# A change to a kernel

A Trainium2 kernel in Tile for eight cores. Each change is traced through the code before it is run; then its result is given, and at the end why.

## The kernel

This version passes the check below.

~~~python
import concourse.bass as bass
import concourse.tile as tile
from concourse import mybir
from concourse.libnrt import PhysicalAddress, get_dma_mask_from_physical, logical_to_physical_core_id
from concourse.masks import make_identity
BF = mybir.dt.bfloat16
F32 = mybir.dt.float32
F16 = mybir.dt.float16
ACT = mybir.ActivationFunctionType
ALU = mybir.AluOpType
AX = mybir.AxisListType
EPS = 1e-5
QD = (64, 64, 128)
def input_shard_spec():
    return {
        "x": ("core_a", ("core_b", "hbm"), None),
        "ctx_4096": ("core_a", ("core_b", "hbm"), None),
        "L0_attn_Wq": (("core_b", "hbm"), None, None),
        "L0_ffn_expert_w": (("core_b", "hbm"), None),
    }
def chip(arm):
    rank = arm.logical % 8
    phys = [logical_to_physical_core_id(arm.logical - rank + r, arm.node_id_4, trn_type="TRN2") for r in range(8)]
    return rank, arm.pa.phys, phys
def send(cc, arm, dst, src, sem, done):
    rank, me, phys = chip(arm)
    mask = get_dma_mask_from_physical(me, me)
    dsts = [bass.Dst(dst, write_sem=sem.sem)]
    for r in (rank ^ 2, rank ^ 3, rank ^ 1):
        pa = PhysicalAddress.from_phys(phys[r])
        assert get_dma_mask_from_physical(me, phys[r]) == mask
        dsts.append(bass.Dst(dst, rid=pa.rid, pnc=pa.pnc, write_sem=sem.sem))
    cc.remote_dma_fused([bass.RemoteDMATransfer(dma_engine_mask=mask, srcs=[src], dsts=dsts)], local_sem=done)
    return bin(mask).count("1")
def kernel(tc: tile.TileContext, ins: dict, outs: list) -> None:
    nc = tc.nc
    pid = nc.partition_id()
    with (
        nc.allow_low_precision("bf16 activations"),
        tc.sbuf_pool(name="w", bufs=1) as wp,
        tc.sbuf_pool(name="p", bufs=2) as pp,
        tc.psum_pool(name="ps", bufs=1) as ps,
    ):
        gath = wp.tile([128, 8, 2, 512], BF, name="gath")
        wqs = [wp.tile([128, 8, n], BF, name="wqs%d" % i) for i, n in enumerate(QD)]
        c16 = [wp.tile([128, 4, 1026], F16, name="c16_%d" % i) for i in range(2)]
        em = wp.tile([128, 4, 1024], BF, name="emall")
        order = (1, 2, 3, 4, 5, 6, 7)
        halves = {1: (7, 8), 2: (0, 1), 3: (2, 3)}
        o_d = outs[0].rearrange("b s n -> (b s) n")
        with tc.collective(replica_groups=[list(range(8))], shared_outs=[gath[:]] + [t[:] for t in wqs + c16 + [em]], sems=17) as cc:
            with tc.manual_schedule():
                fin = body(tc, nc, cc, ins, wp, pp, ps, wqs, c16, em)
            for arm in tc.SwitchCoreId([mybir.EngineType.Pool], n=256):
                rank, me, phys = chip(arm)
                cc.wait_inc(cc.sems[9], 16, block_collective=True)
                def put(to, slot, src, sem):
                    pa = PhysicalAddress.from_phys(phys[to])
                    mask = get_dma_mask_from_physical(me, phys[to])
                    cc.remote_dma(slot, src, remote_sem=cc.sems[sem], pid=pa.pnc, routing_id=pa.rid, dma_engine_mask=mask)
                def got(frm, slot, sem):
                    n = bin(get_dma_mask_from_physical(phys[frm], me)).count("1")
                    cc.wait_inc(cc.sems[sem], n, acquire=[slot])
                whole = {4: 4, 5: 5, 6: 15, 7: 6}
                if rank == 0:
                    for r in order:
                        if r in halves:
                            for h in (1, 0):
                                got(r, gath[:, r, h, :], halves[r][1 - h])
                        else:
                            got(5 if r == 7 else r, gath[:, r, :, :], whole[r])
                elif rank in halves:
                    for h in (1, 0):
                        put(0, gath[:, rank, h, :], fin[:, h], halves[rank][1 - h])
                elif rank == 7:
                    put(5, gath[:, 7, :, :], fin, 6)
                else:
                    put(0, gath[:, rank, :, :], fin, whole[rank])
                    if rank == 5:
                        got(7, gath[:, 7, :, :], 6)
                        put(0, gath[:, 7, :, :], gath[:, 7, :, :], 6)
        o_h = o_d.rearrange("t (h n) -> t h n", h=2)
        with tc.If(pid == 0):
            for r, n, h in ((0, 1, 1), (0, 1, 0), (1, 1, 1), (1, 1, 0), (2, 2, 1), (4, 1, None), (2, 1, 0), (5, 1, None), (3, 1, 0), (6, 1, None), (7, 1, None)):
                to = o_h[128 * r:128 * r + 128 * n].rearrange("(r p) h n -> p r h n", p=128)
                src = gath[:, r:r + n] if r else fin.rearrange("p (r h) n -> p r h n", r=1)
                if h is not None:
                    to, src = to[:, :, h, :], src[:, :, h, :]
                nc.sync.dma_start(out=to, in_=src)
def body(tc, nc, cc, ins, wp, pp, ps, wqs, c16, em_all):
    pe, dve, act, pool, sp = nc.tensor, nc.vector, nc.scalar, nc.gpsimd, nc.sync
    def W(shape, dt, name):
        return wp.tile(shape, dt, name=name)
    def small(n, name, dt=F32):
        return wp.tile([128, n], dt, name=name)
    def bank(tag, shape=(128, 512), dt=F32, name=None):
        return ps.tile(list(shape), dt, name=name or "ps_" + tag, tag=tag, bufs={"A": 2, "S": 2, "M": 2}.get(tag, 1))
    xs = W([128, 1024], BF, "xs")
    wq = W([128, 2, 1024], BF, "wq")
    wq_mine = [W([128, 2, n], BF, "wq_mine%d" % i) for i, n in enumerate(QD)]
    wk = W([128, 8, 256], BF, "wk")
    wv = W([128, 8, 256], BF, "wv")
    cx = W([128, 2, 1024], BF, "cx")
    cq = W([128, 2, 1026], F16, "cq")
    fc1 = W([128, 8, 512], BF, "fc1")
    gate = W([128, 8, 8], BF, "gate")
    up = W([128, 8, 2048], BF, "up")
    ew = W([128, 512], BF, "ew")
    down = W([128, 16, 1024], BF, "down")
    fc2 = W([128, 4, 1024], BF, "fc2")
    rows = W([128, 1536], BF, "rows")
    sc = W([128, 4], BF, "sc")
    warm = W([128, 128], BF, "warm")
    ident = W([128, 128], BF, "ident")
    make_identity(nc, ident[:])
    dve.memset(warm[:], 0.0)
    row0 = W([128, 128], BF, "row0")
    dve.memset(row0[:], 0.0)
    dve.memset(row0[0:1, :], 1.0)
    dve.memset(rows[:, 0:1536], 0.0)
    ident16 = W([128, 128], F16, "ident16")
    ones = W([128, 128], BF, "ones")
    pool.memset(ones[:], 1.0)
    eps = W([128, 1], F32, "eps")
    dve.memset(eps[:], EPS)
    dve.tensor_copy(ident16[:], ident[:])
    act.preload_act_table_set("natural_log_exp_and_others")
    for i, n in enumerate(("L0_xattn_x1_scale", "L0_xattn_x1_zp", "L0_xattn_x2_scale", "L0_xattn_x2_zp")):
        (act if i < 2 else pool).dma_start(out=sc[:, i:i + 1], in_=ins[n][:].partition_broadcast(128))
    def row(name, at, n):
        src = ins[name]
        src = src.rearrange("(o d) h -> o (d h)", o=1) if len(src.shape) == 2 else src.rearrange("(o n) -> o n", o=1)
        sp.dma_start(out=rows[0:1, at:at + n], in_=src)
    kt = lambda w: w.rearrange("(k p) n -> p k n", p=128)
    kv = lambda w: w.rearrange("(k p) d g -> p k (d g)", p=128)
    for i in range(2):
        sp.dma_start(out=wq[:, i, :], in_=kv(ins["L0_attn_Wq"])[:, i, :])
    sp.dma_start(out=xs[:], in_=ins["x"][0])
    for i in range(2):
        sp.dma_start(out=wk[:, 4 * i:4 * i + 4, :], in_=kv(ins["L0_attn_Wk"])[:, 4 * i:4 * i + 4, :])
    row("L0_attn_bk", 1024, 256)
    row("L0_attn_bq", 0, 1024)
    junk = bank("A", name="junk")
    for _ in range(20):
        pe.matmul(junk[:, 0:128], lhsT=warm[:], rhs=warm[:], start=True, stop=True)
    wq4 = [wq[:, i, :].rearrange("p (c r) -> p c r", r=4) for i in range(2)]
    wsum = [bank("S", (128, 2, 64), name="wsum"), bank("S", (128, 192), name="wsum")]
    for i in range(2):
        for r in range(4):
            pe.matmul(wsum[0][:, i, :], lhsT=ident[:], rhs=wq4[i][:, 0:64, r], start=(r == 0), stop=(r == 3))
        if i == 0:
            for _ in range(5):
                pe.matmul(junk[:, 0:128], lhsT=warm[:], rhs=warm[:], start=True, stop=True)
    act.copy(wq_mine[0][:], wsum[0][:])
    for r in range(4):
        pe.matmul(wsum[1][:], lhsT=ident[:], rhs=wq4[1][:, 64:256, r], start=(r == 0), stop=(r == 3))
    for i, c in ((1, 0), (2, 64)):
        n = QD[i]
        act.copy(wq_mine[i][:, 1, :], wsum[1][:, c:c + n])
        dve.tensor_reduce(wq_mine[i][:, 0, :], wq4[0][:, 64 + c:64 + c + n, :], axis=AX.X, op=ALU.add)
    dve.tensor_copy(wv[0:1, 0, 0:1], wq_mine[1][0:1, 1, 0:1])
    for arm in tc.SwitchCoreId([mybir.EngineType.Pool], n=256):
        rank = arm.logical % 8
        for i in range(3):
            slot = wqs[i][:, 2 * (rank % 4):2 * (rank % 4) + 2, :]
            n = send(cc, arm, slot, wq_mine[i][:], cc.sems[12 + i], cc.sems[9])
            cc.wait_inc(cc.sems[9], n, acquire_for_writing=[wq_mine[i][:]])
    for i in range(3):
        cc.wait_inc(cc.sems[12 + i], 64, acquire=[wqs[i][:]])
    def filler(n, tile_):
        for _ in range(n):
            pe.matmul(tile_, lhsT=warm[:], rhs=warm[:], start=True, stop=True)
    def transposed(src, dt, idn, name, evac):
        t = W([128, 8, 128], dt, "t_" + name)
        for h in range(2):
            tp = bank("TV"[h], (128, 4, 128), dt, "tp_" + name)
            for k in range(4):
                pe.transpose(tp[:, k, :], src[:, 512 * h + 128 * k:512 * h + 128 * k + 128], idn[:])
            evac(h, t[:, 4 * h:4 * h + 4, :], tp[:])
        return t
    def copy2(h, o, i):
        if h == 0:
            dve.tensor_copy(o, i)
        else:
            act.copy(o, i)
    xT = transposed(xs, BF, ident, "x", copy2)
    xr = small(256, "xr")
    xs4 = xs[:].rearrange("p (c r) -> p c r", r=4)
    dve.tensor_reduce(xr[:, 0:128], xs4[:, 0:128, :], axis=AX.X, op=ALU.add)
    pool.tensor_tensor(out=xr[:, 128:256], in0=xs4[:, 128:256, 0], in1=xs4[:, 128:256, 1], op=ALU.add)
    for r in (2, 3):
        pool.tensor_tensor(out=xr[:, 128:256], in0=xr[:, 128:256], in1=xs4[:, 128:256, r], op=ALU.add)
    scf = small(4, "scf")
    dve.tensor_copy(scf[:], sc[:])
    rs = small(4, "rs")
    dve.reciprocal(rs[:], scf[:])
    offs = small(4, "offs")
    dve.tensor_scalar(out=offs[:], in0=scf[:], scalar1=1024.0, scalar2=None, op0=ALU.add)
    noff = small(1, "noff")
    act.activation(noff[:], offs[:, 1:2], ACT.Copy, scale=-1.0)
    noff2 = small(1, "noff2")
    act.activation(noff2[:], offs[:, 3:4], ACT.Copy, scale=-1.0)
    lnrs = small(1, "lnrs")
    act.activation(lnrs[:], rs[:, 0:1], ACT.Ln)
    sp.dma_start(out=wv[:], in_=kv(ins["L0_attn_Wv"]))
    row("L0_attn_bv", 1280, 256)
    sp.dma_start(out=cx[:], in_=kt(ins["ctx_4096"][0]))
    sp.dma_start(out=ew[:], in_=ins["L0_ffn_expert_w"][:, :])
    sp.dma_start(out=fc2[:], in_=kt(ins["L0_ffn_fc2_w"]))
    bet = W([128, 1024], BF, "bet")
    sp.dma_start(out=bet[:], in_=ins["L0_ffn_ln_beta"][:].partition_broadcast(128))
    up_d = kt(ins["L0_ffn_up_w"])
    k_sb = W([128, 32, 8], BF, "k_sb")
    q_sb = W([128, 32, 8], BF, "q_sb")
    v_sb = W([128, 8, 32], BF, "v_sb")
    bq4 = rows[:, 0:1024].rearrange("p (c r) -> p r c", r=4)
    def kv_proj(w, b, tag):
        t = bank(tag, (128, 256), name="kv_ps")
        for k in range(8):
            pe.matmul(t[:], lhsT=xT[:, k, :], rhs=w[:, k, :], start=(k == 0), stop=False)
        pe.matmul(t[:], lhsT=row0[:], rhs=rows[:, b:b + 256], start=False, stop=True)
        return t
    filler(4, junk[:, 0:128])
    t = kv_proj(wk, 1024, "M")
    dve.tensor_copy(k_sb[:].rearrange("p e g -> p (e g)"), t[:])
    q_ps = [bank("A", (128, 64), name="q_ps"), bank("S", (128, 64), name="q_ps"), bank("S", (128, 128), name="q_ps")]
    parts = [slice(0, 64), slice(64, 128), slice(128, 256)]
    for i in range(3):
        for r in range(4):
            pe.matmul(q_ps[i][:], lhsT=row0[:], rhs=bq4[:, r, parts[i]], start=(r == 0), stop=False)
        for k in range(8):
            pe.matmul(q_ps[i][:], lhsT=xT[:, k, :], rhs=wqs[i][:, k, :], start=False, stop=(k == 7))
        act.copy(q_sb[:].rearrange("p d g -> p (d g)")[:, parts[i]], q_ps[i][:])
    s1 = small(5, "s1")
    s2 = small(5, "s2")
    sq = wk[:, 0:4, :].rearrange("p a b -> p (a b)")
    act.activation(sq, xs[:], ACT.Copy, scale=1 / 1024.0, accum_out=s1[:, 0:1])
    sx = small(1, "sx")
    act.activation(sq, xs[:], ACT.Square, scale=1 / 32.0, accum_out=sx[:])
    act.activation(s2[:, 0:1], sx[:], ACT.Identity, bias=eps[:])
    y1 = [bank("M", name="y1") for _ in range(2)]
    for h in range(2):
        pe.matmul(y1[h][:], lhsT=ident[:], rhs=xs[:, 512 * h:512 * h + 512], start=True, stop=True)
    DV = GV = 6
    p1s, ss, p2s, avs = {}, {}, {}, {}
    def P1(q, dv=DV):
        p1s[q] = p1 = pp.tile([128, 8, 32, 8], BF, name="p1", tag="p1", bufs=3)
        for eng, lo, hi in ((dve, 0, dv), (pool, dv, 8)):
            n = hi - lo
            eng.tensor_tensor(
                out=p1[:, lo:hi],
                in0=q_sb[:, 8 * q + lo:8 * q + hi, None, :].broadcast_to([128, n, 32, 8]),
                in1=k_sb[:, None, :, :].broadcast_to([128, n, 32, 8]),
                op=ALU.mult,
            )
    def S(q, mid=None):
        ss[q] = s = bank("S", (128, 8, 32), name="s")
        for g in range(8):
            if g == 4 and mid:
                mid()
            pe.matmul(s[:].rearrange("p d e -> p (d e)"), lhsT=ident[:], rhs=p1s[q][:, :, :, g].rearrange("p d e -> p (d e)"), start=(g == 0), stop=(g == 7))
    nms = {}
    def NM(q):
        nms[q] = nm = pp.tile([128, 8], BF, name="nm", tag="nm")
        dve.tensor_reduce(nm[:], ss[q][:], axis=AX.X, op=ALU.max, negate=True)
    def MX(q):
        s = ss[q]
        pe.matmul(s[:], lhsT=ident[:], rhs=nms[q][:, :, None].broadcast_to([128, 8, 32]), start=False, stop=True, skip_group_check=True)
    def EX(q):
        p2s[q] = p2 = pp.tile([128, 9, 8, 32], BF, name="p2", tag="p2", bufs=3)
        act.activation(p2[:, 8], ss[q][:], ACT.Exp, scale=float(1.0 / 32 ** 0.5))
    def P2(q, parts=1):
        p2 = p2s[q]
        w = 32 // parts
        for c in range(parts):
            es = slice(w * c, w * c + w)
            for eng, lo, hi in ((pool, GV, 8), (dve, 0, GV)):
                n = hi - lo
                eng.tensor_tensor(
                    out=p2[:, lo:hi, :, es],
                    in0=p2[:, 8:9, :, es].broadcast_to([128, n, 8, w]),
                    in1=v_sb[:, lo:hi, None, es].broadcast_to([128, n, 8, w]),
                    op=ALU.mult,
                )
    def AV(q, mid=None, at=12):
        avs[q] = av = bank("VT"[q % 2], (128, 8, 9), name="av")
        for e in range(32):
            if e == at and mid:
                mid()
            pe.matmul(av[:], lhsT=ident[:], rhs=p2s[q][:, :, :, e].rearrange("p g d -> p d g"), start=(e == 0), stop=(e == 31))
    ats = {}
    sa = small(4, "sa")
    def AT1(q):
        av = avs[q]
        rc = pp.tile([128, 8], F32, name="rc", tag="rc")
        dve.reciprocal(rc[:], av[:, :, 8])
        ats[q] = at = pp.tile([128, 8, 8], BF, name="at", tag="at")
        dve.scalar_tensor_tensor(
            out=at[:], in0=av[:, :, 0:8], scalar=1.0, in1=rc[:, :, None].broadcast_to([128, 8, 8]),
            op0=ALU.mult, op1=ALU.mult, accum_out=sa[:, q:q + 1],
        )
    def MO(q):
        at = ats[q]
        atf = at[:].rearrange("p d g -> p (d g)")
        wt = pp.tile([128, 64], F32, name="wt", tag="wt")
        dve.scalar_tensor_tensor(out=wt[:], in0=xr[:, 64 * q:64 * q + 64], scalar=0.5, in1=atf, op0=ALU.mult, op1=ALU.add)
        dve.scalar_tensor_tensor(out=s1[:, q + 1:q + 2], in0=sa[:, q:q + 1], scalar=4 / 1024.0, in1=s1[:, q:q + 1], op0=ALU.mult, op1=ALU.add)
        wj = pp.tile([128, 64], F32, name="wj", tag="wj")
        dve.tensor_tensor_reduce(
            out=wj[:], in0=atf, in1=wt[:], scale=4 / 1024.0, scalar=s2[:, q:q + 1],
            op0=ALU.mult, op1=ALU.add, accum_out=s2[:, q + 1:q + 2],
        )
    def AT2(q):
        at = ats[q]
        h, c = q // 2, 256 * (q % 2)
        pe.matmul(
            y1[h][:, c:c + 256], lhsT=ident[:],
            rhs=at[:].rearrange("p d g -> p (d g)")[:, :, None].broadcast_to([128, 64, 4]),
            start=False, stop=True, skip_group_check=True,
        )
    csum = small(2, "csum")
    def CC(k):
        dve.tensor_scalar(out=cx[:, k, :], in0=cx[:, k, :], scalar1=lo[:], scalar2=hi[:], op0=ALU.max, op1=ALU.min)
    def CA(k):
        act.activation(cq[:, k, 0:1024], cx[:, k, :], ACT.Identity, bias=offs[:, 3:4], scale=rs[:, 2:3], accum_out=csum[:, k:k + 1])
        act.activation(cq[:, k, 1024:1025], csum[:, k:k + 1], ACT.Identity, bias=noff2[:], scale=1.0 / 1024)
    def CS(k, then):
        for arm in tc.SwitchCoreId([mybir.EngineType.Pool], n=256):
            n = send(cc, arm, c16[k][:, arm.logical % 4, :], cq[:, k, :], cc.sems[10 + k], cc.sems[9])
            then()
            cc.wait_inc(cc.sems[9], n, acquire_for_writing=[cq[:, k, :]])
        cc.wait_inc(cc.sems[10 + k], 64, acquire=[c16[k][:]])
    def mx(q):
        if q not in nms:
            NM(q)
        MX(q)
        EX(q)
    P1(0, 7)
    lo = small(1, "lo")
    dve.scalar_tensor_tensor(out=lo[:], in0=scf[:, 3:4], scalar=-1.0, in1=scf[:, 2:3], op0=ALU.mult, op1=ALU.mult)
    hi = small(1, "hi")
    dve.scalar_tensor_tensor(out=hi[:], in0=scf[:, 2:3], scalar=255.0, in1=lo[:], op0=ALU.mult, op1=ALU.add)
    P1(1)
    S(0)
    P1(2)
    t = kv_proj(wv, 1280, "A")
    act.copy(v_sb[:], t[:].rearrange("p (e g) -> p g e", g=8))
    mx(0)
    CC(0)
    CC(1)
    dve.memset(cq[:, :, 1025:1026], 1.0)
    S(1)
    P2(0)
    CA(0)
    CS(0, lambda: pool.memset(fc1[0:1, 0, 0:1], 0.0))
    sp.dma_start(out=fc1[:], in_=kt(ins["L0_ffn_fc1_w"]))
    sp.dma_start(out=gate[:], in_=kt(ins["L0_ffn_gate_w"]))
    ewp = bank("A", (128, 4, 128), BF, name="ewp")
    def ew_transposed():
        for m in range(4):
            pe.transpose(ewp[:, m, :], ew[:, 128 * m:128 * m + 128], ident[:])
    def mid():
        ew_transposed()
        mx(1)
    S(2, mid=mid)
    P1(3)
    NM(2)
    AV(0)
    P2(1)
    CA(1)
    mx(2)
    AT1(0)
    S(3)
    CS(1, lambda: pool.memset(up[0:1, 0, 0:1], 0.0))
    for c in range(4):
        sp.dma_start(out=up[:, :, 512 * c:512 * c + 512], in_=up_d[:, :, 512 * c:512 * c + 512])
    gam = W([128, 1024], BF, "gam")
    sp.dma_start(out=gam[:], in_=ins["L0_ffn_ln_gamma"][:].partition_broadcast(128))
    ewT = wq[:, 1, 0:512].rearrange("p (m k) -> p m k", m=4)
    act.copy(ewT, ewp[:])
    P2(2)
    AV(1, mid=lambda: mx(3), at=26)
    AT2(0)
    s12 = small(1, "s12")
    dve.tensor_tensor(out=s12[:], in0=scf[:, 0:1], in1=scf[:, 2:3], op=ALU.mult)
    ns12 = small(1, "ns12")
    dve.tensor_scalar(out=ns12[:], in0=s12[:], scalar1=-1.0, scalar2=None, op0=ALU.mult)
    MO(0)
    ns12z = small(1, "ns12z")
    dve.tensor_tensor(out=ns12z[:], in0=ns12[:], in1=offs[:, 3:4], op=ALU.mult)
    AT1(1)
    P2(3)
    AV(2, mid=lambda: AT2(1), at=20)
    y01 = W([128, 512], F32, "y01")
    act.copy(y01[:], y1[0][:])
    AT1(2)
    MO(1)
    MO(2)
    AV(3, mid=lambda: AT2(2), at=26)
    AT1(3)
    MO(3)
    emp = [bank("A", name="emp") for _ in range(2)]
    def em_mm(h, ms):
        for m in ms:
            pe.matmul(emp[h][:], lhsT=ewT[:, m, :], rhs=fc2[:, m, 512 * h:512 * h + 512], start=(m == 0), stop=(m == 3))
    em_mm(0, range(3))
    AT2(3)
    em_mm(0, (3,))
    em_mm(1, range(4))
    junk = bank("V", name="junk2")
    filler(6, junk[:, 0:128])
    def ln_rstd(var, bias, name):
        l = small(1, name + "_l")
        act.activation(l[:], var, ACT.Ln, bias=bias)
        r = small(1, name + "_r")
        act.activation(r[:], l[:], ACT.Exp, scale=-0.5)
        return r
    mean1 = s1[:, 4:5]
    mm = small(1, "mm")
    act.activation(mm[:], sa[:, 3:4], ACT.Square, bias=s1[:, 3:4], scale=4 / 1024.0)
    l1 = small(1, "l1")
    act.activation(l1[:], mm[:], ACT.Ln, bias=s2[:, 4:5], scale=-1.0)
    qa = small(1, "qa")
    act.activation(qa[:], l1[:], ACT.Exp, scale=-0.5, bias=lnrs[:])
    qb = small(1, "qb")
    dve.scalar_tensor_tensor(out=qb[:], in0=mean1, scalar=qa[:], in1=offs[:, 1:2], op0=ALU.mult, op1=ALU.subtract, reverse1=True)
    q1 = W([128, 1024], F16, "q1")
    def qclamp(cs):
        z = q1[:, cs]
        dve.tensor_scalar(out=z, in0=z, scalar1=1024.0, scalar2=1279.0, op0=ALU.max, op1=ALU.min)
    qt = [slice(256 * c, 256 * c + 256) for c in range(4)]
    q1T = W([128, 8, 128], F16, "q1T")
    qtp = [bank(t, (128, 2, 128), F16, "tp_q1") for t in "SVST"]
    def qtr(c):
        for j in range(2):
            pe.transpose(qtp[c][:, j, :], q1[:, 256 * c + 128 * j:256 * c + 128 * j + 128], ident16[:])
    def qevac(c):
        to, frm = q1T[:, 2 * c:2 * c + 2, :], qtp[c][:]
        if c % 2:
            dve.tensor_scalar(out=to, in0=frm, scalar1=offs[:, 1:2], scalar2=None, op0=ALU.subtract)
        else:
            act.activation(to, frm, ACT.Identity, bias=noff[:])
    for c in (2, 3):
        act.activation(q1[:, qt[c]], y1[1][:, 256 * c - 512:256 * c - 256], ACT.Identity, bias=qb[:], scale=qa[:])
    for c, eng in ((0, dve), (1, pool)):
        eng.tensor_scalar(out=q1[:, qt[c]], in0=y01[:, qt[c]], scalar1=qa[:], scalar2=qb[:], op0=ALU.mult, op1=ALU.add)
    for c in range(4):
        qclamp(qt[c])
        qtr(c)
    for c in range(4):
        qevac(c)
    em_mine = wq[:, 0, :]
    for h in range(2):
        act.copy(em_mine[:, 512 * h:512 * h + 512], emp[h][:])
    for arm in tc.SwitchCoreId([mybir.EngineType.Pool], n=256):
        send(cc, arm, em_all[:, arm.logical % 4, :], em_mine, cc.sems[16], cc.sems[9])
        pool.memset(down[0:1, 0, 0:1], 0.0)
        pool.memset(down[0:1, 0, 512:513], 0.0)
    cc.wait_inc(cc.sems[16], 64, acquire=[em_all[:]])
    dn_d = kt(ins["L0_ffn_down_w"])
    for c in range(2):
        sp.dma_start(out=down[:, 8 * c:8 * c + 8, 0:512], in_=dn_d[:, 8 * c:8 * c + 8, 0:512])
    for n in (512, 768):
        sp.dma_start(out=down[:, :, n:n + 256], in_=dn_d[:, :, n:n + 256])
    x1n = fc2[:, 2, :]
    xa = small(1, "xa")
    dve.tensor_tensor(out=xa[:], in0=qa[:], in1=scf[:, 0:1], op=ALU.mult)
    xo = small(1, "xo")
    dve.tensor_scalar(out=xo[:], in0=mean1, scalar1=xa[:], scalar2=-1.0, op0=ALU.mult, op1=ALU.mult)
    o = [bank("S", name="o0"), bank("S", (128, 256), name="o1"), bank("A", (128, 256), name="o2")]
    ocols = [slice(0, 512), slice(512, 768), slice(768, 1024)]
    x2 = wk[:, 0:4, :].rearrange("p a b -> p (a b)")
    x2T = W([128, 8, 128], BF, "x2T")
    def xmm(i, ks):
        for k in ks:
            pe.matmul(o[i][:], lhsT=q1T[:, k, :], rhs=c16[k % 2][:, k // 2, ocols[i]], start=(k == 0), stop=(k == 7))
    def xout(i):
        dve.scalar_tensor_tensor(out=x2[:, ocols[i]], in0=o[i][:], scalar=s12[:], in1=x1n[:, ocols[i]], op0=ALU.mult, op1=ALU.add)
    om = bank("V", (128, 2), name="om")
    tps = [bank(t, (128, 4, 128), BF, "tp_x2") for t in "TV"]
    def tpx(ks):
        for k in ks:
            pe.transpose(tps[k // 4][:, k % 4, :], x2[:, 128 * k:128 * k + 128], ident[:])
    def tevac(eng, a, b):
        t = tps[a // 4][:, a % 4:a % 4 + b - a, :]
        (act.copy if eng is act else dve.tensor_copy)(x2T[:, a:b, :], t)
    xmm(0, range(2))
    for k in range(8):
        pe.matmul(om[:], lhsT=q1T[:, k, :], rhs=c16[k % 2][:, k // 2, 1024:1026], start=(k == 0), stop=(k == 7))
    xmm(0, range(2, 8))
    xmm(1, range(8))
    xp = small(1, "xp")
    dve.tensor_scalar(out=xp[:], in0=om[:, 0:1], scalar1=ns12[:], scalar2=xo[:], op0=ALU.mult, op1=ALU.add)
    xq = small(1, "xq")
    dve.scalar_tensor_tensor(out=xq[:], in0=om[:, 1:2], scalar=ns12z[:], in1=xp[:], op0=ALU.mult, op1=ALU.add)
    act.activation(x1n[:, 0:512], y1[0][:], ACT.Identity, bias=xq[:], scale=xa[:])
    dve.tensor_scalar(out=x1n[:, 512:1024], in0=y1[1][:], scalar1=xa[:], scalar2=xq[:], op0=ALU.mult, op1=ALU.add)
    st2 = W([128, 2, 6], F32, "st2")
    lat = bank("A", (128, 4, 128), name="lat")
    def fc1_mm(ks):
        for m in range(4):
            for k in ks:
                pe.matmul(
                    lat[:, m, :], lhsT=fc1[:, k, 128 * m:128 * m + 128], rhs=x2T[:, k, :],
                    start=(m == 0 and k == 0), stop=(k == 7), skip_group_check=True,
                )
    xout(0)
    tpx(range(4))
    tevac(act, 0, 4)
    xmm(2, range(8))
    xout(1)
    tpx((4, 5))
    tevac(act, 4, 6)
    fc1_mm(range(4))
    xout(2)
    tpx((6, 7))
    tevac(dve, 6, 8)
    fc1_mm((4, 5))
    fc1_mm((6, 7))
    for h in range(2):
        dve.bn_stats(st2[:, h, :], x2[:, 512 * h:512 * h + 512])
    mv2 = small(2, "mv2")
    dve.bn_aggr(mv2[:], st2[:].rearrange("p a b -> p (a b)"))
    ve2 = small(1, "ve2")
    dve.tensor_scalar(out=ve2[:], in0=mv2[:, 1:2], scalar1=EPS, scalar2=None, op0=ALU.add)
    eps3 = small(1, "eps3")
    dve.tensor_scalar(out=eps3[:], in0=ve2[:], scalar1=ve2[:], scalar2=EPS, op0=ALU.mult, op1=ALU.mult)
    lg = bank("T", (128, 8), name="lg")
    for k in range(8):
        pe.matmul(lg[:], lhsT=x2T[:, k, :], rhs=gate[:, k, :], start=(k == 0), stop=(k == 7))
    rstd2 = ln_rstd(ve2[:], 0.0, "ln2")
    top = small(8, "top")
    dve.max(top[:], lg[:])
    rw = small(1, "rw")
    dve.tensor_tensor(out=rw[:], in0=top[:, 0:1], in1=top[:, 1:2], op=ALU.add)
    drw = W([128, 128], BF, "drw")
    dve.tensor_scalar(out=drw[:], in0=ident[:], scalar1=rw[:], scalar2=None, op0=ALU.mult)
    hT = fc2[:, 0:2, :].rearrange("p a (b n) -> p (a b) n", n=128)
    def up_chunk(c):
        hp = bank("S", (128, 4, 128), name="hp")
        for j in range(4):
            m = 4 * c + j
            for k in range(8):
                pe.matmul(hp[:, j, :], lhsT=up[:, k, 128 * m:128 * m + 128], rhs=x2T[:, k, :], start=(k == 0), stop=(k == 7))
        rT = pp.tile([128, 4, 128], BF, name="rT", tag="rT")
        act.activation(rT[:], hp[:], ACT.Relu)
        dve.tensor_tensor(out=hT[:, 4 * c:4 * c + 4, :], in0=rT[:], in1=rT[:], op=ALU.mult)
    up_chunk(0)
    rwb = bank("A", (128, 128), name="rwb")
    pe.matmul(rwb[:], lhsT=ones[:], rhs=drw[:], start=True, stop=True)
    rwb_sb = W([128, 128], F32, "rwb_sb")
    act.copy(rwb_sb[:], rwb[:])
    eT = W([128, 4, 128], BF, "eT")
    dve.tensor_tensor(out=eT[:], in0=lat[:], in1=rwb_sb[:, None, :].broadcast_to([128, 4, 128]), op=ALU.mult)
    xb = wk[:, 4:8, :].rearrange("p a b -> p (a b)")
    act.activation(xb, x2, ACT.Copy, scale=rstd2[:])
    up_chunk(1)
    pool.tensor_tensor(out=xb, in0=xb, in1=bet[:], op=ALU.add)
    up_chunk(2)
    up_chunk(3)
    nident = W([128, 128], BF, "nident")
    dve.tensor_scalar(out=nident[:], in0=ident[:], scalar1=-1.0, scalar2=None, op0=ALU.mult)
    fg = wv[:, 0:4, :].rearrange("p a b -> p (a b)")
    djunk = xT[:].rearrange("p a b -> p (a b)")
    ajunk = xs
    cols = [slice(0, 512), slice(512, 768), slice(768, 896), slice(896, 1024)]
    last, head = cols[3], slice(0, 896)
    N = 1024.0
    def dots(out, a, b, scale, init=0.0, junk=None):
        dve.tensor_tensor_reduce(out=junk, in0=a, in1=b, scale=scale, scalar=init, op0=ALU.mult, op1=ALU.add, accum_out=out)
    stx = W([128, 2, 6], F32, "stx")
    for h in range(2):
        dve.bn_stats(stx[:, h, :], xb[:, 512 * h:512 * h + 512])
    mvx = small(2, "mvx")
    dve.bn_aggr(mvx[:], stx[:].rearrange("p a b -> p (a b)"))
    vxe = small(1, "vxe")
    dve.tensor_scalar(out=vxe[:], in0=mvx[:, 1:2], scalar1=EPS, scalar2=None, op0=ALU.add)
    xc = x2
    dve.tensor_scalar(out=xc, in0=xb, scalar1=mvx[:, 0:1], scalar2=None, op0=ALU.subtract)
    su = W([128, 3, 3], F32, "su")
    uu = small(3, "uu")
    sg = small(2, "sg")
    gg = small(1, "gg")
    act.activation(ajunk[:, head], gam[:, head], ACT.Copy, scale=-1.0, accum_out=sg[:, 0:1])
    act.activation(ajunk[:, head], gam[:, head], ACT.Square, scale=1 / 32.0, accum_out=gg[:])
    dots(sg[:, 1:2], xc[:, head], gam[:, head], -2 / N, junk=djunk[:, head])
    f = [bank("M", name="f0"), bank("M", (128, 256), name="f1"), bank("A", (128, 128), name="f2"), bank("T", (128, 128), name="f3")]
    st3 = W([128, 4, 6], F32, "st3")
    for i in range(4):
        c = cols[i]
        for m in range(16):
            pe.matmul(f[i][:], lhsT=hT[:, m, :], rhs=down[:, m, c], start=(m == 0), stop=False)
        for k in range(4):
            pe.matmul(f[i][:], lhsT=eT[:, k, :], rhs=em_all[:, k, c], start=False, stop=(k == 3))
        if i < 3:
            before = lambda j: su[:, i - 1, j:j + 1] if i else 0.0
            dots(su[:, i, 0:1], f[i][:], gam[:, c], 1.0, before(0), fg[:, c])
            dve.bn_stats(st3[:, i, :], f[i][:])
            act.activation(ajunk[:, c], fg[:, c], ACT.Square, scale=1 / 32.0, accum_out=uu[:, i:i + 1])
            dots(su[:, i, 1:2], fg[:, c], xc[:, c], 2 / N, before(1), djunk[:, c])
            n = c.stop - c.start
            at = (c.start + 512) % 1024
            dots(su[:, i, 2:3], fg[:, c], gam[:, c], -2 / N, before(2), djunk[:, at:at + n])
    uu3 = small(1, "uu3")
    dve.tensor_reduce(uu3[:], uu[:], axis=AX.X, op=ALU.add)
    dve.bn_stats(st3[:, 3, :], f[3][:])
    mv3 = small(2, "mv3")
    dve.bn_aggr(mv3[:], st3[:].rearrange("p a b -> p (a b)"))
    m3 = mv3[:, 0:1]
    ycols = [slice(512, 896), last, slice(0, 384), slice(384, 512)]
    y3 = [bank(b, (128, c.stop - c.start), name="y3") for b, c in zip("SVSM", ycols)]
    for i in (0, 2, 3):
        pe.matmul(y3[i][:], lhsT=ident[:], rhs=fg[:, ycols[i]], start=True, stop=False)
    l3 = small(1, "l3")
    act.activation(l3[:], mv3[:, 1:2], ACT.Ln, bias=eps3[:])
    dm = W([128, 128], BF, "dm")
    pool.tensor_scalar(out=dm[:], in0=ident[:], scalar1=m3, scalar2=-1.0, op0=ALU.mult, op1=ALU.mult)
    for i in (0, 2, 3):
        pe.matmul(y3[i][:], lhsT=dm[:], rhs=gam[:, ycols[i]], start=False, stop=False)
    se = small(1, "se")
    dve.scalar_tensor_tensor(out=fg[:, last], in0=f[3][:], scalar=m3, in1=gam[:, last], op0=ALU.subtract, op1=ALU.mult, accum_out=se[:])
    s3 = W([128, 1], BF, "s3")
    act.activation(s3[:], l3[:], ACT.Exp, scale=0.5)
    ee1 = small(1, "ee1")
    act.activation(ajunk[:, last], fg[:, last], ACT.Square, scale=1 / 32.0, accum_out=ee1[:])
    n = small(2, "n")
    dve.scalar_tensor_tensor(out=n[:], in0=sg[:], scalar=m3, in1=su[:, 2, 0:2], op0=ALU.mult, op1=ALU.add)
    t = small(1, "t")
    pool.tensor_scalar(out=t[:], in0=gg[:], scalar1=m3, scalar2=su[:, 2, 2:3], op0=ALU.mult, op1=ALU.add)
    ee0 = small(1, "ee0")
    pool.tensor_scalar(out=ee0[:], in0=t[:], scalar1=m3, scalar2=uu3[:], op0=ALU.mult, op1=ALU.add)
    pe.matmul(y3[1][:], lhsT=ident[:], rhs=fg[:, last], start=True, stop=False)
    m4 = small(1, "m4")
    dve.tensor_scalar(out=m4[:], in0=n[:, 0:1], scalar1=se[:], scalar2=1 / N, op0=ALU.add, op1=ALU.mult)
    xi = small(1, "xi")
    dve.scalar_tensor_tensor(out=xi[:], in0=s3[:], scalar=vxe[:], in1=n[:, 1:2], op0=ALU.mult, op1=ALU.add)
    dr = W([128, 128], BF, "dr")
    dve.tensor_scalar(out=dr[:], in0=ident[:], scalar1=s3[:], scalar2=None, op0=ALU.mult)
    xe = small(1, "xe")
    dots(xe[:], fg[:, last], xc[:, last], 2 / N, xi[:], djunk[:, 0:128])
    for i in range(4):
        pe.matmul(y3[i][:], lhsT=dr[:], rhs=xc[:, ycols[i]], start=False, stop=True)
    ve = small(1, "ve")
    dve.scalar_tensor_tensor(out=ve[:], in0=m4[:], scalar=m4[:], in1=ee0[:], op0=ALU.mult, op1=ALU.subtract, reverse1=True)
    v4 = small(1, "v4")
    dve.scalar_tensor_tensor(out=v4[:], in0=s3[:], scalar=xe[:], in1=ve[:], op0=ALU.mult, op1=ALU.add)
    rstd4 = ln_rstd(v4[:], ee1[:], "ln4")
    nmr4 = small(1, "nmr4")
    dve.tensor_scalar(out=nmr4[:], in0=m4[:], scalar1=rstd4[:], scalar2=-1.0, op0=ALU.mult, op1=ALU.mult)
    fin = W([128, 1024], BF, "fin")
    for i in range(4):
        c = ycols[i]
        if i in (0, 3):
            dve.tensor_scalar(out=fin[:, c], in0=y3[i][:], scalar1=m4[:], scalar2=rstd4[:], op0=ALU.subtract, op1=ALU.mult)
        else:
            act.activation(fin[:, c], y3[i][:], ACT.Identity, bias=nmr4[:], scale=rstd4[:])
    return fin[:].rearrange("p (h n) -> p h n", h=2)
~~~

## The check

Each version is built for the chip and then run in the instruction-level simulator with its race detector on. The run must end, and the outputs must be finite and agree with the reference within bounds. A version can fail by a data race, a semaphore race, a deadlock, NaN or inf, wrong values, a read of memory that it has not written, or a refusal by the build. The simulator fills memory that was never written with NaN and refuses most reads of bytes that still belong to an earlier tile. Tile gives a tile its slot at its first write; tiles of one tag take their slots in the order in which the code first writes them, while other ready work may be reordered; a deadlock over slots is found when the kernel is built.

## Change 1, to the kernel above

~~~diff
--- before.py
+++ after.py
@@ -10,12 +10,13 @@
 ALU = mybir.AluOpType
 AX = mybir.AxisListType
 EPS = 1e-5
-QD = (64, 64, 128)
+QD = (128, 128)
 def input_shard_spec():
     return {
         "x": ("core_a", ("core_b", "hbm"), None),
         "ctx_4096": ("core_a", ("core_b", "hbm"), None),
         "L0_attn_Wq": (("core_b", "hbm"), None, None),
+        "L0_attn_Wk": (("core_b", "hbm"), None, None),
         "L0_ffn_expert_w": (("core_b", "hbm"), None),
     }
 def chip(arm):
@@ -43,14 +44,15 @@
     ):
         gath = wp.tile([128, 8, 2, 512], BF, name="gath")
         wqs = [wp.tile([128, 8, n], BF, name="wqs%d" % i) for i, n in enumerate(QD)]
+        wk = wp.tile([128, 8, 256], BF, name="wk")
         c16 = [wp.tile([128, 4, 1026], F16, name="c16_%d" % i) for i in range(2)]
         em = wp.tile([128, 4, 1024], BF, name="emall")
         order = (1, 2, 3, 4, 5, 6, 7)
         halves = {1: (7, 8), 2: (0, 1), 3: (2, 3)}
         o_d = outs[0].rearrange("b s n -> (b s) n")
-        with tc.collective(replica_groups=[list(range(8))], shared_outs=[gath[:]] + [t[:] for t in wqs + c16 + [em]], sems=17) as cc:
+        with tc.collective(replica_groups=[list(range(8))], shared_outs=[gath[:]] + [t[:] for t in wqs + c16 + [em, wk]], sems=17) as cc:
             with tc.manual_schedule():
-                fin = body(tc, nc, cc, ins, wp, pp, ps, wqs, c16, em)
+                fin = body(tc, nc, cc, ins, wp, pp, ps, wqs, wk, c16, em)
             for arm in tc.SwitchCoreId([mybir.EngineType.Pool], n=256):
                 rank, me, phys = chip(arm)
                 cc.wait_inc(cc.sems[9], 16, block_collective=True)
@@ -87,7 +89,7 @@
                 if h is not None:
                     to, src = to[:, :, h, :], src[:, :, h, :]
                 nc.sync.dma_start(out=to, in_=src)
-def body(tc, nc, cc, ins, wp, pp, ps, wqs, c16, em_all):
+def body(tc, nc, cc, ins, wp, pp, ps, wqs, wk, c16, em_all):
     pe, dve, act, pool, sp = nc.tensor, nc.vector, nc.scalar, nc.gpsimd, nc.sync
     def W(shape, dt, name):
         return wp.tile(shape, dt, name=name)
@@ -98,7 +100,6 @@
     xs = W([128, 1024], BF, "xs")
     wq = W([128, 2, 1024], BF, "wq")
     wq_mine = [W([128, 2, n], BF, "wq_mine%d" % i) for i, n in enumerate(QD)]
-    wk = W([128, 8, 256], BF, "wk")
     wv = W([128, 8, 256], BF, "wv")
     cx = W([128, 2, 1024], BF, "cx")
     cq = W([128, 2, 1026], F16, "cq")
@@ -108,6 +109,7 @@
     ew = W([128, 512], BF, "ew")
     down = W([128, 16, 1024], BF, "down")
     fc2 = W([128, 4, 1024], BF, "fc2")
+    wk_mine = W([128, 2, 256], BF, "wk_mine")
     rows = W([128, 1536], BF, "rows")
     sc = W([128, 4], BF, "sc")
     warm = W([128, 128], BF, "warm")
@@ -117,6 +119,9 @@
     row0 = W([128, 128], BF, "row0")
     dve.memset(row0[:], 0.0)
     dve.memset(row0[0:1, :], 1.0)
+    row4 = W([128, 128], BF, "row4")
+    dve.memset(row4[:], 0.0)
+    dve.memset(row4[0:4, :], 1.0)
     dve.memset(rows[:, 0:1536], 0.0)
     ident16 = W([128, 128], F16, "ident16")
     ones = W([128, 128], BF, "ones")
@@ -133,57 +138,52 @@
         sp.dma_start(out=rows[0:1, at:at + n], in_=src)
     kt = lambda w: w.rearrange("(k p) n -> p k n", p=128)
     kv = lambda w: w.rearrange("(k p) d g -> p k (d g)", p=128)
-    for i in range(2):
-        sp.dma_start(out=wq[:, i, :], in_=kv(ins["L0_attn_Wq"])[:, i, :])
+    wq_d = kv(ins["L0_attn_Wq"])
+    wqh = [slice(0, 512), slice(512, 1024)]
+    sp.dma_start(out=wk_mine[:], in_=kv(ins["L0_attn_Wk"]))
+    sp.dma_start(out=wq[:, :, wqh[0]], in_=wq_d[:, :, wqh[0]])
     sp.dma_start(out=xs[:], in_=ins["x"][0])
-    for i in range(2):
-        sp.dma_start(out=wk[:, 4 * i:4 * i + 4, :], in_=kv(ins["L0_attn_Wk"])[:, 4 * i:4 * i + 4, :])
     row("L0_attn_bk", 1024, 256)
-    row("L0_attn_bq", 0, 1024)
-    junk = bank("A", name="junk")
-    for _ in range(20):
-        pe.matmul(junk[:, 0:128], lhsT=warm[:], rhs=warm[:], start=True, stop=True)
-    wq4 = [wq[:, i, :].rearrange("p (c r) -> p c r", r=4) for i in range(2)]
-    wsum = [bank("S", (128, 2, 64), name="wsum"), bank("S", (128, 192), name="wsum")]
-    for i in range(2):
-        for r in range(4):
-            pe.matmul(wsum[0][:, i, :], lhsT=ident[:], rhs=wq4[i][:, 0:64, r], start=(r == 0), stop=(r == 3))
-        if i == 0:
-            for _ in range(5):
-                pe.matmul(junk[:, 0:128], lhsT=warm[:], rhs=warm[:], start=True, stop=True)
-    act.copy(wq_mine[0][:], wsum[0][:])
+    bq_d = ins["L0_attn_bq"].rearrange("(o d) h -> o (d h)", o=1)
     for r in range(4):
-        pe.matmul(wsum[1][:], lhsT=ident[:], rhs=wq4[1][:, 64:256, r], start=(r == 0), stop=(r == 3))
-    for i, c in ((1, 0), (2, 64)):
-        n = QD[i]
-        act.copy(wq_mine[i][:, 1, :], wsum[1][:, c:c + n])
-        dve.tensor_reduce(wq_mine[i][:, 0, :], wq4[0][:, 64 + c:64 + c + n, :], axis=AX.X, op=ALU.add)
-    dve.tensor_copy(wv[0:1, 0, 0:1], wq_mine[1][0:1, 1, 0:1])
+        sp.dma_start(out=rows[r:r + 1, 0:1024 - r], in_=bq_d[:, r:1024])
     for arm in tc.SwitchCoreId([mybir.EngineType.Pool], n=256):
         rank = arm.logical % 8
-        for i in range(3):
-            slot = wqs[i][:, 2 * (rank % 4):2 * (rank % 4) + 2, :]
-            n = send(cc, arm, slot, wq_mine[i][:], cc.sems[12 + i], cc.sems[9])
-            cc.wait_inc(cc.sems[9], n, acquire_for_writing=[wq_mine[i][:]])
-    for i in range(3):
-        cc.wait_inc(cc.sems[12 + i], 64, acquire=[wqs[i][:]])
+        n = send(cc, arm, wk[:, 2 * (rank % 4):2 * (rank % 4) + 2, :], wk_mine[:], cc.sems[14], cc.sems[9])
+        pool.memset(wq[0:1, 0, 512:513], 0.0)
+        cc.wait_inc(cc.sems[9], n, acquire_for_writing=[wk_mine[:]])
+    sp.dma_start(out=wq[:, :, wqh[1]], in_=wq_d[:, :, wqh[1]])
+    sp.dma_start(out=wv[:], in_=kv(ins["L0_attn_Wv"]))
+    row("L0_attn_bv", 1280, 256)
+    cc.wait_inc(cc.sems[14], 64, acquire=[wk[:]])
+    junk = bank("A", name="junk")
     def filler(n, tile_):
         for _ in range(n):
             pe.matmul(tile_, lhsT=warm[:], rhs=warm[:], start=True, stop=True)
-    def transposed(src, dt, idn, name, evac):
-        t = W([128, 8, 128], dt, "t_" + name)
-        for h in range(2):
-            tp = bank("TV"[h], (128, 4, 128), dt, "tp_" + name)
-            for k in range(4):
-                pe.transpose(tp[:, k, :], src[:, 512 * h + 128 * k:512 * h + 128 * k + 128], idn[:])
-            evac(h, t[:, 4 * h:4 * h + 4, :], tp[:])
-        return t
-    def copy2(h, o, i):
-        if h == 0:
-            dve.tensor_copy(o, i)
-        else:
-            act.copy(o, i)
-    xT = transposed(xs, BF, ident, "x", copy2)
+    def wq_sum(i):
+        t = bank("S", (128, 2, 128), name="wsum")
+        w4 = wq[:, :, wqh[i]].rearrange("p a (c r) -> p a c r", r=4)
+        for r in range(4):
+            pe.matmul(t[:], lhsT=ident[:], rhs=w4[:, :, :, r], start=(r == 0), stop=(r == 3))
+        act.copy(wq_mine[i][:], t[:])
+    def wq_send(i, then):
+        for arm in tc.SwitchCoreId([mybir.EngineType.Pool], n=256):
+            rank = arm.logical % 8
+            n = send(cc, arm, wqs[i][:, 2 * (rank % 4):2 * (rank % 4) + 2, :], wq_mine[i][:], cc.sems[12 + i], cc.sems[9])
+            then()
+            cc.wait_inc(cc.sems[9], n, acquire_for_writing=[wq_mine[i][:]])
+        cc.wait_inc(cc.sems[12 + i], 64, acquire=[wqs[i][:]])
+    filler(22, junk[:, 0:128])
+    wq_sum(0)
+    wq_send(0, lambda: None)
+    filler(6, junk[:, 0:128])
+    xT = W([128, 8, 128], BF, "t_x")
+    for c, b in enumerate("TVMM"):
+        tp = bank(b, (128, 2, 128), BF, "tp_x")
+        for k in range(2):
+            pe.transpose(tp[:, k, :], xs[:, 256 * c + 128 * k:256 * c + 128 * k + 128], ident[:])
+        (act.copy if c % 2 else dve.tensor_copy)(xT[:, 2 * c:2 * c + 2, :], tp[:])
+    filler(6, junk[:, 0:128])
     xr = small(256, "xr")
     xs4 = xs[:].rearrange("p (c r) -> p c r", r=4)
     dve.tensor_reduce(xr[:, 0:128], xs4[:, 0:128, :], axis=AX.X, op=ALU.add)
@@ -202,35 +202,28 @@
     act.activation(noff2[:], offs[:, 3:4], ACT.Copy, scale=-1.0)
     lnrs = small(1, "lnrs")
     act.activation(lnrs[:], rs[:, 0:1], ACT.Ln)
-    sp.dma_start(out=wv[:], in_=kv(ins["L0_attn_Wv"]))
-    row("L0_attn_bv", 1280, 256)
-    sp.dma_start(out=cx[:], in_=kt(ins["ctx_4096"][0]))
-    sp.dma_start(out=ew[:], in_=ins["L0_ffn_expert_w"][:, :])
-    sp.dma_start(out=fc2[:], in_=kt(ins["L0_ffn_fc2_w"]))
-    bet = W([128, 1024], BF, "bet")
-    sp.dma_start(out=bet[:], in_=ins["L0_ffn_ln_beta"][:].partition_broadcast(128))
     up_d = kt(ins["L0_ffn_up_w"])
     k_sb = W([128, 32, 8], BF, "k_sb")
     q_sb = W([128, 32, 8], BF, "q_sb")
     v_sb = W([128, 8, 32], BF, "v_sb")
-    bq4 = rows[:, 0:1024].rearrange("p (c r) -> p r c", r=4)
+    bq4 = rows[:, 0:1024].rearrange("p (c r) -> p r c", r=4)[:, 0, :]
     def kv_proj(w, b, tag):
         t = bank(tag, (128, 256), name="kv_ps")
         for k in range(8):
             pe.matmul(t[:], lhsT=xT[:, k, :], rhs=w[:, k, :], start=(k == 0), stop=False)
         pe.matmul(t[:], lhsT=row0[:], rhs=rows[:, b:b + 256], start=False, stop=True)
         return t
-    filler(4, junk[:, 0:128])
-    t = kv_proj(wk, 1024, "M")
+    t = kv_proj(wk, 1024, "A")
     dve.tensor_copy(k_sb[:].rearrange("p e g -> p (e g)"), t[:])
-    q_ps = [bank("A", (128, 64), name="q_ps"), bank("S", (128, 64), name="q_ps"), bank("S", (128, 128), name="q_ps")]
-    parts = [slice(0, 64), slice(64, 128), slice(128, 256)]
-    for i in range(3):
-        for r in range(4):
-            pe.matmul(q_ps[i][:], lhsT=row0[:], rhs=bq4[:, r, parts[i]], start=(r == 0), stop=False)
+    def q_proj(tag, lo, hi):
+        t = bank(tag, (128, hi - lo), name="q_ps")
+        pe.matmul(t[:], lhsT=row4[:], rhs=bq4[:, lo:hi], start=True, stop=False)
         for k in range(8):
-            pe.matmul(q_ps[i][:], lhsT=xT[:, k, :], rhs=wqs[i][:, k, :], start=False, stop=(k == 7))
-        act.copy(q_sb[:].rearrange("p d g -> p (d g)")[:, parts[i]], q_ps[i][:])
+            pe.matmul(t[:], lhsT=xT[:, k, :], rhs=wqs[lo // 128][:, k, lo % 128:lo % 128 + hi - lo], start=False, stop=(k == 7))
+        act.copy(q_sb[:].rearrange("p d g -> p (d g)")[:, lo:hi], t[:])
+    q_proj("A", 0, 64)
+    q_proj("S", 64, 128)
+    wq_sum(1)
     s1 = small(5, "s1")
     s2 = small(5, "s2")
     sq = wk[:, 0:4, :].rearrange("p a b -> p (a b)")
@@ -336,16 +329,23 @@
         MX(q)
         EX(q)
     P1(0, 7)
+    wq_send(1, lambda: pool.memset(cx[0:1, 0, 0:1], 0.0))
+    sp.dma_start(out=cx[:], in_=kt(ins["ctx_4096"][0]))
+    sp.dma_start(out=ew[:], in_=ins["L0_ffn_expert_w"][:, :])
+    sp.dma_start(out=fc2[:], in_=kt(ins["L0_ffn_fc2_w"]))
+    bet = W([128, 1024], BF, "bet")
+    sp.dma_start(out=bet[:], in_=ins["L0_ffn_ln_beta"][:].partition_broadcast(128))
     lo = small(1, "lo")
     dve.scalar_tensor_tensor(out=lo[:], in0=scf[:, 3:4], scalar=-1.0, in1=scf[:, 2:3], op0=ALU.mult, op1=ALU.mult)
     hi = small(1, "hi")
     dve.scalar_tensor_tensor(out=hi[:], in0=scf[:, 2:3], scalar=255.0, in1=lo[:], op0=ALU.mult, op1=ALU.add)
     P1(1)
     S(0)
-    P1(2)
     t = kv_proj(wv, 1280, "A")
+    q_proj("S", 128, 256)
     act.copy(v_sb[:], t[:].rearrange("p (e g) -> p g e", g=8))
     mx(0)
+    P1(2)
     CC(0)
     CC(1)
     dve.memset(cq[:, :, 1025:1026], 1.0)
~~~

### Trace

1. The diff, hunk by hunk.
 - `QD = (128, 128)`: two Wq pieces. `L0_attn_Wk` becomes sharded like Wq.
 - `wk` moves to `kernel`, joins `shared_outs`, and is passed to `body`.
 - `wk_mine` [128,2,256] and `row4` [128,128] are new.
 - Loads: `wk_mine`, then Wq column half 0, `xs`, bk, and bq as four shifted rows.
 - `wk_mine` is sent on `cc.sems[14]`. A one-element Pool memset of `wq` precedes the half 1 load. `wv` and bv loads move up.
 - `wq_sum`/`wq_send` replace the old sums (tag S, sems 12 and 13).
 - xT is built in four banks, tags T, V, M, M.
 - `kv_proj(wk)` uses tag A; `q_proj` uses A, S, S with one bias matmul.
 - `wq_send(1)` and the cx, ew, fc2 and bet loads come after `P1(0, 7)`. `P1(2)` moves behind `mx(0)`.

2. Wk sharding. `kv(ins["L0_attn_Wk"])` must give [128, 2, 256], hence 256 rows per core. The spec entry equals the one for Wq, whose shard already loaded as `wq[:, i, :]` with i in 0, 1. Rank 0 fills `wk[:, 0:2]`, rank 1 fills 2:4, rank 3 fills 6:8. `send` targets self, ^2, ^3 and ^1, so each core receives all four slots. Shapes and indices agree.

3. Semaphore 14. Four senders add 16 each, and `cc.wait_inc(cc.sems[14], 64, acquire=[wk[:]])` waits for the full 64. Wq now uses `12 + i` with i in 0, 1, thus 12 and 13. Number 14 has no second user, and 15 and 16 keep theirs. The local `sems[9]` is used in strict turns on Pool: send wk, wait n; send wq0, wait n; send wq1, wait n; then the CS sends. No two sends are outstanding under it.

4. Can a remote write of `wk` hit a local reuse? `sq = wk[:, 0:4, :]` is written by ACT, and later `x2` lives there and `xb` in `wk[:, 4:8, :]`. All four writers have landed by 64, and the local writes follow `kv_proj(wk)` reads, a tracked dependency. No local write precedes the arrival. Nothing sends to `wk` twice.

5. Gating of the second Wq half. `pool.memset(wq[0:1, 0, 512:513], 0.0)` overlaps the destination `wq[:, :, wqh[1]]`, so the SP load is ordered behind the memset and overwrites the zero. Half 0 covers columns 0:512, disjoint from 512. Pool reaches the memset after the wk send, whose source load is first on SP. SP's gated load is later, so no cycle arises. The same pattern for `cx[0:1, 0, 0:1]` precedes the whole `cx` load.

6. `wq_sum`. `wq[:, :, 0:512]` regrouped gives [128,2,128,4]; `w4[:, :, :, r]` is [128,2,128], 256 columns, and t holds 1 KiB of a 2 KiB bank. One start at r=0 and stop at r=3 form one group. For i=1 the columns are 512:1024, sums 128:256. `wqs[lo // 128][:, k, lo % 128:...]` yields wqs[0] 0:64, wqs[0] 64:128, wqs[1] 0:128. Correct.

7. Bias. `rows[r:r + 1, 0:1024 - r]` takes bq[r:1024], so rows[r, 4c] = bq[4c + r]. For c=0, r=3: bq[3]. For c=127, r=2: bq[510]. For c=255, r=3: column 1020, below 1021, bq[1023]. `bq4` picks column 4c; `row4` has ones in partitions 0 to 3, so the matmul sums the four. Rows 4 to 127 are zero from the full memset, which the loads overwrite in order. The untouched tail columns are zero and are not selected. The rank-2 rearrange of bq matches the "(o d) h" branch of `row`; Wq's own d and g axes fit a two-dimensional bias.

8. Tag A, two slots: junk (0), kv_ps of Wk (1), q_ps 0:64 (0), kv_ps of Wv (1), ewp (0). Slot 0 frees after the last filler, which precedes kv_proj on PE; slot 1 after the `k_sb` copy; slot 0 again after the q copy. No later write to the first junk exists: the late filler uses `junk2`.

9. Tag S, two slots: wsum0, q_ps 64:128, wsum1, s0, q_ps 128:256, s1. wsum1 waits for the copy to `wq_mine[0]`; s0 for the q copy; q_ps 128:256 for the copy to `wq_mine[1]`; s1 for the q copy of 128:256, which is issued in `q_proj` before `S(1)`. Each release comes earlier in its engine's order. Tag M gets two tp_x, then the two y1, after their evacuations. T and V get one tp_x each, then av.

10. Could Pool and the cores wait in a ring? Pool issues `P1(0, 7)`'s part, needing q_sb 0:64 and k_sb, which need only wqs[0] and wk. Then `wq_send(1)` needs `wq_mine[1]`, made by `wq_sum(1)` placed ahead of `S(0)` on PE. `q_proj("S", 128, 256)` then waits for wqs[1], sent by peers on the same symmetric path. No core holds back its send for a later arrival. That suspicion ends here.

11. Readers of q_sb. `P1(0)` uses 0:64, `P1(1)` 64:128, `P1(2)` 128:192. `P1(2)` now follows `q_proj` 128:256. On DVE `NM(0)` precedes it and needs only `S(0)`, so PE supplies it.

12. Removed names: `transposed`, `copy2`, `wq4` and the old `parts` list have no remaining reader; `P2` has its own `parts`. `bet`, `ew`, `fc2` and `cx` are loaded before their uses. The xT transposes write BF pairs of even unit-step runs.

13. Space. Shared tiles: 16384 + 4096 + 4096 + 16416 + 8192 = 49184. xs to cq: 19464, giving 68648. fc1 to fc2: 83072, giving 151720. rows, masks and small constants: 4364, giving 156084. xT, xr, bet, k/q/v and scalars: 6716, giving 162800. gam, y01, q1, q1T, x2T, eT, fin and 128-wide tiles: 14848, giving 177648. Statistics and scalars about 430, giving about 178080. Rotating pool: 12288 + 13824 + 3424 = 29536, giving about 207610. New tiles add 1024 + 256: about 208890. Rounding some 70 small tiles to 32 bytes adds about 2 KiB, about 210900, below the roughly 212992 bytes usable that the Trainium skill gives for SBUF. Tight, but it fits on this sum.

14. Weighing. No access found lacks an order, and no semaphore has two meanings. The riskiest new access is the reuse of the now remotely written `wk` as `sq`; it is closed by `cc.wait_inc(cc.sems[14], 64, acquire=[wk[:]])` ahead of the projection. The remaining doubt is the space margin of about 2 KiB. The forecast is a pass.

Verdict before the run: it passes the check (chance of passing: 82 in 100).

### Result

The version passed the check.

## Why change 1 passed

A near version failed with a semaphore race:

~~~text
concourse.bass_interp.WorkerRaceCondition: Worker process crashed during simulation: 1 (exit code 1), 2 (exit code 1), 3 (exit code 1), 4 (exit code 1)
Worker 1 raised bass_rust.SemaphoreRace: Pool (I-6640) waits for semaphore $110 collective_9_88 >= 48, which can be met by Pool (I-179) (incremented it to 16), Pool (I-721) (incremented it to 32), Pool (I-1086) (incremented it to 48) and also by Pool (I-1671) (incremented it to 64), Pool (I-2520) (incremented it to 80), Pool (I-3502) (incremented it to 96): on hardware the wait may pass after either.
(The other workers' errors are in this exception's `raised`, and on stderr.)
~~~

From that version to this one:

~~~diff
--- before.py
+++ after.py
@@ -110,5 +110,5 @@
     down = W([128, 16, 1024], BF, "down")
     fc2 = W([128, 4, 1024], BF, "fc2")
-    wk_mine = down[:, 0, 0:512].rearrange("p (k n) -> p k n", k=2)
+    wk_mine = W([128, 2, 256], BF, "wk_mine")
     rows = W([128, 1536], BF, "rows")
     sc = W([128, 4], BF, "sc")
@@ -141,5 +141,5 @@
     wq_d = kv(ins["L0_attn_Wq"])
     wqh = [slice(0, 512), slice(512, 1024)]
-    sp.dma_start(out=wk_mine, in_=kv(ins["L0_attn_Wk"]))
+    sp.dma_start(out=wk_mine[:], in_=kv(ins["L0_attn_Wk"]))
     sp.dma_start(out=wq[:, :, wqh[0]], in_=wq_d[:, :, wqh[0]])
     sp.dma_start(out=xs[:], in_=ins["x"][0])
@@ -150,6 +150,7 @@
     for arm in tc.SwitchCoreId([mybir.EngineType.Pool], n=256):
         rank = arm.logical % 8
-        n = send(cc, arm, wk[:, 2 * (rank % 4):2 * (rank % 4) + 2, :], wk_mine, cc.sems[14], cc.sems[9])
+        n = send(cc, arm, wk[:, 2 * (rank % 4):2 * (rank % 4) + 2, :], wk_mine[:], cc.sems[14], cc.sems[9])
         pool.memset(wq[0:1, 0, 512:513], 0.0)
+        cc.wait_inc(cc.sems[9], n, acquire_for_writing=[wk_mine[:]])
     sp.dma_start(out=wq[:, :, wqh[1]], in_=wq_d[:, :, wqh[1]])
     sp.dma_start(out=wv[:], in_=kv(ins["L0_attn_Wv"]))
@@ -169,6 +170,7 @@
         for arm in tc.SwitchCoreId([mybir.EngineType.Pool], n=256):
             rank = arm.logical % 8
-            send(cc, arm, wqs[i][:, 2 * (rank % 4):2 * (rank % 4) + 2, :], wq_mine[i][:], cc.sems[12 + i], cc.sems[9])
+            n = send(cc, arm, wqs[i][:, 2 * (rank % 4):2 * (rank % 4) + 2, :], wq_mine[i][:], cc.sems[12 + i], cc.sems[9])
             then()
+            cc.wait_inc(cc.sems[9], n, acquire_for_writing=[wq_mine[i][:]])
         cc.wait_inc(cc.sems[12 + i], 64, acquire=[wqs[i][:]])
     filler(22, junk[:, 0:128])
~~~

The delicate place is `cc.sems[9]`, the one slot on which all six of a core's `send` calls report their local completion: wk, two Wq pieces, two `c16` pieces and `em_all`.

By the settled rule, `cc.wait_inc` on a slot of `cc.sems` without `block_collective=True` executes nothing itself: it announces a count. The wait that really runs on Pool is `cc.wait_inc(cc.sems[9], 16, block_collective=True)`, and its target is everything announced so far. The total must therefore equal everything sent, save for increments ordered after the wait or after all the increments that it counts. Here the wk send, each `wq_send` and each `CS` announce n, which the message's steps of 16 give as 16. With the last 16 that makes 96 for six sends, so only all six can meet the wait.

The near version lacked the announcements after the wk send and in `wq_send`. Three announcements remained, a total of 48, while six increments ran to 96. The message shows exactly that: a wait for `>= 48` that the first three increments meet, with three more to 64, 80 and 96. That I-6640 is the blocking wait is likely; the message gives no source line.

The added lines `cc.wait_inc(cc.sems[9], n, acquire_for_writing=[wk_mine[:]])` and its `wq_mine[i]` twin prevent it by what they announce. No later write of either buffer is printed.

On a chip. No chip run of this version is shown, and a pass in the simulator leaves that open.

The trace in hindsight. The forecast was right, but the real risk was closed by a wrong mechanism. Step 3 decided it. Its "send wk, wait n; send wq0, wait n" and "No two sends are outstanding under it" are false: those calls execute nothing, and several sends may be in flight. What holds is the sum, six announcements of 16 against six increments, 96. The step also left out the `em_all` send, whose 16 is announced by the blocking wait.

Step 14 named the reuse of `wk` as `sq` as riskiest; the near run points to `cc.sems[9]`. The space total in step 13 recounts, except that the printed statistics and scalars sum to about 520 bytes, not 430, and that the padding is an estimate; the accepted build settles that doubt. Step 7 rested on the unprinted shape of bq.

To carry over. When a send is added or split on a completion semaphore shared with other sends, add up every increment and every announced `cc.wait_inc` count on that slot up to the blocking wait: the two totals must agree, save for increments ordered after the wait or after all the increments that it counts, even where the buffer in `acquire_for_writing` is not written again.
